# A change to a kernel

A Trainium2 kernel in raw Bass. Each change is traced through the code before it is run; then its result is given, and at the end why.

## The inputs

From the reference program:

~~~python
kernel_name = 'mk_seq_preln_d2_jaxref_r8_3b0ab9'
~~~

The reference program's inputs, by name, type and shape:

~~~text
L0_attn_x: float32 [8, 256, 256]
L0_attn_w_qkv: float32 [256, 768]
L0_attn_w_out: float32 [256, 256]
L0_attn_q_gamma: float32 [16]
L0_attn_k_gamma: float32 [16]
L0_ffn_router_w: float32 [16, 256]
L0_ffn_router_bias: float32 [16]
L0_ffn_Wu: float32 [16, 256, 128]
L0_ffn_Wg: float32 [16, 256, 128]
L0_ffn_Wd: float32 [16, 128, 256]
L0_ffn_Su: float32 [1, 256, 256]
L0_ffn_Sg: float32 [1, 256, 256]
L0_ffn_Sd: float32 [1, 256, 256]
L1_attn_w_q: float32 [256, 256]
L1_attn_w_kv: float32 [32, 256]
L1_attn_w_proj: float32 [256, 256]
L1_attn_b_proj: float32 [256]
L1_ffn_router_w: float32 [256, 32]
L1_ffn_router_bias: float32 [32]
L1_ffn_w_gate: float32 [32, 256, 128]
L1_ffn_w_up: float32 [32, 256, 128]
L1_ffn_w_down: float32 [32, 128, 256]
L1_ffn_sw_gate: float32 [256, 256]
L1_ffn_sw_up: float32 [256, 256]
L1_ffn_sw_down: float32 [256, 256]
~~~

## The kernel

This version passes the check below. Parts that the changes do not touch are left out, as marked.

~~~python
# ... lines 1 to 4 stand in the diff
F32R = mybir.dt.float32r
I32 = mybir.dt.int32
ALU = mybir.AluOpType
ACT = mybir.ActivationFunctionType
AX_X = mybir.AxisListType.X
P = 128
H = 256
FC = H // P
B, N = 8, 256
T = B * N
NT = T // P
TB = N // P
NH, HD = 16, 16
PAIRS = NH // 2
STK = 4 * HD
QUADS = PAIRS // 2
TRI = N + P
HV = 32
HALF_HEADS = NH // 2
NEG = -1e30
LN_EPS = 1e-5
# ... lines 26 to 28 left out
BLK = 512
# ... lines 30 to 35 left out
EXPERTS = (16, 32)
TOPK = (2, 8)
PAD = 16
REGION = P + T
# ... lines 40 to 42 left out
def row_width(layer):
    return H + 2 * EXPERTS[layer]
# ... lines 45 to 54 left out
class Chain:
    def __init__(self, sem, per_round):
        self.sem, self.per_round = sem, per_round
# ... lines 58 to 63 left out
    def wait(self, eng):
        eng.wait_ge(self.sem, self.base + self.n)
    def end(self):
        assert self.n == self.per_round, (self.n, self.per_round)
def wait(eng, sem, value):
    if isinstance(value, int) and value <= 0:
        return
    eng.wait_ge(sem, value)
# ... lines 72 to 80 left out
def passed(eng, sem):
    eng.sem_inc(sem, 1)
def split_passes(hi_a, lo_a, hi_b, lo_b):
    return ((hi_a, hi_b), (hi_a, lo_b), (lo_a, hi_b))
def prepare(nc, env, x_tiles, plain, weights, rope, tri_dram, dram):
    ident, ident_r, mask_r, sel_head, half_neg = (
# ... lines 87 to 89 left out
    with semaphores(nc) as make_sem, ExitStack() as ctx:
# ... lines 91 to 149 left out
        def _(act):
            for (dram, *_), raw, sem in zip(weights, raws, loaded):
                act.dma_start(raw[:], dram).then_inc(sem, 16)
            for (_, _, hi, _), raw, sem in zip(weights, raws, loaded):
                act.wait_ge(sem, 16)
                nc.scalar.activation(hi[:], raw[:], ACT.Copy).then_inc(hi_done, 1)
        @block.vector
        def _(dve):
# ... lines 158 to 164 left out
            nc.vector.tensor_tensor(sel_head[:], head[:, 0].unsqueeze(2).to_broadcast([P, NH, P]),
                                    head[:, 1].unsqueeze(2).to_broadcast([P, NH, P]), ALU.add).then_inc(rounded, 1)
            for i, ((_, _, hi, lo), raw, sem) in enumerate(zip(weights, raws, loaded)):
                dve.wait_ge(sem, 16)
                dve.wait_ge(hi_done, i + 1)
                nc.vector.tensor_tensor(lo[:], raw[:], hi[:].bitcast(F32), ALU.subtract).then_inc(lo_done, 1)
            dve.wait_ge(rope_loaded, 32)
            dve.wait_ge(gamma_loaded, 32)
            for t in range(TB):
                nc.vector.tensor_tensor(tab_c[:, t], gam[:], cs[:, 0, t].unsqueeze(1).to_broadcast([P, 2, HD]),
                                        ALU.mult)
                for a, b in ((0, half), (half, 0)):
                    last = nc.vector.tensor_tensor(
                        tab_s[:, t, :, a:a + half], gam[:, :, b:b + half],
                        cs[:, 1, t, a:a + half].unsqueeze(1).to_broadcast([P, 2, half]), ALU.mult)
            last.then_inc(tables_done, 1)
            dve.wait_ge(tri_loaded, 16)
            nc.vector.tensor_copy(env["tri_r"][:], tri[:]).then_inc(tables_done, 1)
# ... lines 183 to 189 stand in the diff
        wts["qkv_hi"], wts["qkv_lo"], wts["out_hi"], wts["out_lo"], wts["tab_c"], wts["tab_s"])
    bias = wts.get("bias")
    multi = layer == 0
    NK = NH if multi else 1
    QK = (NH + NK) * HD
# ... lines 195 to 198 left out
    NQ, NV = 3, 4
# ... lines 200 to 202 left out
    rounds = range(-3, B + 3 if front is None else B + 4)
    def live(s):
        return 0 <= s < B
    gs = [f"group{i}" for i in range(NF)]
    def group_turns(first, end):
# ... lines 208 to 217 stand in the diff
    exp_scale = HD ** -0.5 if multi else 1.0
    pre = f"a{layer}_"
    with semaphores(nc) as make_sem, ExitStack() as ctx:
        def sb(name, shape, dt=F32):
            return ctx.enter_context(nc.sbuf_tensor(pre + name, shape, dt))
        def pb(name, shape):
            return ctx.enter_context(nc.psum_tensor(pre + name, shape, F32))
        def sem(name):
            return make_sem(pre + name)
        stats = sb("stats", [P, TB, 6])
        mv = sb("mv", [P, TB, 2])
        var_eps = sb("var_eps", [P, TB])
# ... lines 230 to 255 stand in the diff
        probs = sb("probs", [P, NPB, 2, TRI])
        av_sb = [sb(f"av_sb{i}", [P, 2, N]) for i in range(2)]
        recip = sb("recip", [P, 2, TB, HALF_HEADS])
# ... lines 259 to 264 stand in the diff
            E = EXPERTS[layer]
            rows, xT, place_at, cum = front["rows"], front["xT"], front["place_at"], front["cum"]
            router, router_bias, const = front["router"], front["router_bias"], front["const"]
            tri_r, ones_r = env["tri_r"], env["ones_r"]
# ... lines 269 to 289 left out
            chosen_both = sb("chosen_both", [P, E])
            chT = sb("chT", [E, TB, P], F32R)
# ... lines 292 to 297 stand in the diff
        ps_p = pb("ps_p", [P, 512])
        t_out = [sem(f"t_out{i}") for i in range(2)]
        y_ready = sem("y_ready")
        yT_ps = sem("yT_ps")
# ... lines 302 to 305 left out
        var_ready = sem("var_ready")
        rstd_ready = sem("rstd_ready")
# ... lines 308 to 328 left out
        out_added = sem("out_added")
# ... lines 330 to 336 left out
        f_chT_ps = sem("f_chT_ps")
        f_ranks_ps = sem("f_ranks_ps")
# ... lines 339 to 344 stand in the diff
        waited_pool = sem("waited_pool")
        dve_ln = Chain(sem("dve_ln"), 1)
# ... lines 347 to 355 left out
        def turn_free(eng, name, s):
            wait(eng, t_out[bank(name, s)], place[name, s] // 2)
        def turn_done(eng, name, s):
            eng.wait_ge(t_out[bank(name, s)], place[name, s] // 2 + 1)
        def t_bank(name, s):
            return ps_t[bank(name, s)]
        def head_view(ap, t):
            return ap[:, t, :].rearrange("p (k h d) -> p k h d", k=2, d=HD)
        def table(tab, t, lo=0, hi=HD):
# ... lines 365 to 367 left out
        def copy_group(copy, s, i):
            t, g = divmod(i, NG)
            first, count, is_key = groups[g]
            src = t_bank(gs[i], s)[:, 0:count * P].rearrange("p (k n) -> p k n", n=P)
            cols = slice(t * P, (t + 1) * P)
            if is_key:
                at = first - PAIRS
# ... lines 375 to 377 left out
            last.then_inc(t_out[bank(gs[i], s)], 1)
# ... lines 379 to 392 left out
        def _(pe):
# ... lines 394 to 398 left out
                        last = nc.tensor.transpose(t_bank("yT", s)[:, c * N + t * P:c * N + (t + 1) * P],
                                                   y[:, t, c * P:(c + 1) * P], ident[:])
                last.then_inc(yT_ps, 1)
            def project(out, t, lo, hi, first):
                n = 0
                for c in range(FC):
                    for a, w in split_passes(yT_hi, yT_lo, wqkv_hi, wqkv_lo):
                        last = nc.tensor.matmul(out, a[:, c, t * P:(t + 1) * P], w[:, c, lo:hi],
                                                start=first and n == 0, stop=n == 3 * FC - 1,
                                                skip_group_check=True)
                        n += 1
                return last
# ... lines 411 to 427 left out
            def proj_group(s, n):
                i = group_order[n]
                t, g = divmod(i, NG)
                first, count, _ = groups[g]
# ... lines 432 to 461 left out
                    last = nc.tensor.transpose(t_bank("maxT", s)[:, i * P:(i + 1) * P].bitcast(F32R),
                                               max_stack[:, t].rearrange("p c h s -> p (c h s)"), ident_r[:])
                last.then_inc(maxT_ps, 1)
            def shifted_scores(s, j):
# ... lines 466 to 475 left out
                for hh, out in enumerate(banks):
                    last = nc.tensor.matmul(out[:, 0:TRI], sel_head[half_rows(hh), 2 * j + hh],
                                            maxT[half_rows(hh), 0:TRI], start=False, stop=True,
                                            skip_group_check=True)
# ... lines 480 to 498 left out
            def half_transpose(s, half):
                pe.wait_ge(av_out, 2 * s + half + 1)
                turn_free(pe, f"half{half}", s)
                for t in range(TB):
                    for g in range(2):
                        at = (2 * t + g) * P
# ... lines 505 to 540 left out
                        last = nc.tensor.transpose(t_bank("xT", m)[:, c * N + t * P:c * N + (t + 1) * P],
                                                   rows[:, TB * m + t, c * P:(c + 1) * P], ident[:])
# ... lines 543 to 548 left out
                        last = nc.tensor.matmul(t_bank("logits", m)[:, t * E:(t + 1) * E],
                                                xT[:, c, (TB * m + t) * P:(TB * m + t + 1) * P], router[:, c, :],
                                                start=t == 0 and c == 0, stop=c == FC - 1, skip_group_check=True)
# ... lines 552 to 556 left out
                    last = nc.tensor.transpose(t_bank("chT", m)[0:E, t * P:(t + 1) * P].bitcast(F32R),
                                               chosen_r[:, t], ident_r[:])
                last.then_inc(f_chT_ps, 1)
            def front_ranks(m):
# ... lines 561 to 569 left out
                nc.tensor.matmul(out[:, E:2 * E], ones_r[:], chosen_r[:, 0], start=False, stop=True,
                                 skip_group_check=True)
                for t in range(TB):
                    last = nc.tensor.matmul(out[:, (TB + t) * E:(TB + t + 1) * E], chT[:, t], tri_r[0:E, 0:E],
                                            start=False, stop=True, skip_group_check=True)
# ... lines 575 to 580 stand in the diff
                    if live(i):
                        scores(i, j)
# ... lines 583 to 613 left out
                    if j == 2 and fronted(i - 4):
# ... lines 615 to 620 stand in the diff
                act.wait_ge(yT_ps, s + 1)
# ... lines 622 to 625 left out
                nc.scalar.activation(yT_hi[:].rearrange("p c n -> p (c n)"), t_bank("yT", s)[:],
                                     ACT.Copy).then_inc(yT_hi_done, 1)
            def keep_qk(s, t):
                act.wait_ge(qk_ps, TB * s + t + 1)
                wait(act, rot_done, TB * (s - 1) + t + 1)
                if multi:
                    wait(act, ss_done, TB * (s - 1) + t + 1)
                    nc.scalar.activation(sq[:, t], ps_p[:, 0:QK], ACT.Square).then_inc(sq_done, 1)
                else:
                    wait(act, av_ps, QUADS * (s - NV + 1))
                    nc.scalar.activation(v[s % NV][:, t, 0, 0:HD], ps_p[:, QK:QK + VW], ACT.Copy)
                nc.scalar.activation(qk_raw[:, t], ps_p[:, 0:QK], ACT.Copy).then_inc(raw_done, 1)
            def copy_v(s):
# ... lines 639 to 641 left out
                wait(act, av_ps, QUADS * (s - NV + 1))
                nc.scalar.activation(v[s % NV][:, :, :, 0:HD],
                                     ps_p[:, 0:TB * VW].rearrange("p (t h d) -> p t h d", t=TB, d=HD),
                                     ACT.Copy).then_inc(v_done, 1)
            def stack_his(s, t):
# ... lines 647 to 649 left out
                nc.scalar.activation(k_stack(t)[:, :, :, 0], k_part(rotated, t),
                                     ACT.Copy).then_inc(stack_hi, 1)
# ... lines 652 to 666 left out
            def outputs(s, half):
                act.wait_ge(av_ps, QUADS * s + (half + 1) * QUADS // 2)
                wait(act, half_ps, 2 * s + half - 1)
                nc.scalar.activation(av_sb[half][:].rearrange("p g n -> p (g n)"), ps_av[:],
                                     ACT.Copy).then_inc(av_out, 1)
            def out_hi(s):
                act.wait_ge(oT_ps, s + 1)
                wait(act, out_ps, s)
                nc.scalar.activation(oT_hi[:].rearrange("p c n -> p (c n)"), t_bank("oT", s)[:],
                                     ACT.Copy).then_inc(oT_hi_done, 1)
            def ln_apply(s):
                if front is None:
                    return
                act.wait_ge(rstd_ready, s + 1)
                wait(act, yT_ps, s)
# ... lines 682 to 684 left out
                last.then_inc(y_ready, 1)
            def front_apply(m):
                act.wait_ge(f_rstd_ready, m + 1)
                for t in range(TB):
                    last = nc.scalar.activation(rows[:, TB * m + t, 0:H], x[:, TB * m + t], ACT.Identity,
                                                bias=f_shift[:, t:t + 1], scale=f_rstd[:, t:t + 1])
                last.then_inc(f_applied, 1)
            def front_xT(m):
                act.wait_ge(f_xT_ps, m + 1)
                nc.scalar.activation(xT[:, :, m * N:(m + 1) * N],
                                     t_bank("xT", m)[:].rearrange("p (c n) -> p c n", n=N),
                                     ACT.Copy).then_inc(t_out[bank("xT", m)], 1)
            def front_exp(m):
                act.wait_ge(f_logits_ps, m + 1)
                wait(act, f_scored, m)
                nc.scalar.activation(f_exp[:].rearrange("p t e -> p (t e)"), t_bank("logits", m)[:, 0:TB * E], ACT.Exp,
                                     scale=-1.0).then_inc(t_out[bank("logits", m)], 1)
            def front_chT(m):
                act.wait_ge(f_chT_ps, m + 1)
                wait(act, f_ranks_ps, m)
                nc.scalar.activation(chT[:].rearrange("e t p -> e (t p)"), t_bank("chT", m)[0:E, 0:TB * P],
# ... lines 706 to 715 stand in the diff
                            keep_group(done, n)
# ... lines 717 to 747 left out
        def _(dve):
            def ln_stats(s):
                dve_ln.start(s)
                wait(dve, y_ready, s)
# ... lines 752 to 767 left out
                nc.vector.tensor_tensor(yT_lo[:].rearrange("p c n -> p (c n)"), t_bank("yT", s)[:],
                                        yT_hi[:].rearrange("p c n -> p (c n)").bitcast(F32),
                                        ALU.subtract).then_inc(t_out[bank("yT", s)], 1)
# ... lines 771 to 856 left out
                nc.vector.tensor_tensor(oT_lo[:].rearrange("p c n -> p (c n)"), t_bank("oT", s)[:],
                                        oT_hi[:].rearrange("p c n -> p (c n)").bitcast(F32),
                                        ALU.subtract).then_inc(t_out[bank("oT", s)], 1)
# ... lines 860 to 931 left out
            def route_places(m):
# ... lines 933 to 936 left out
                nc.vector.tensor_tensor(cum[:], cum[:].bitcast(F32), chosen_both[:], ALU.add).then_inc(f_cum, 1)
# ... lines 938 to 942 left out
                last.then_inc(t_out[bank("ranks", m)], 1)
                turn_done(dve, "ranks", m)
                for t in range(TB):
                    last = nc.vector.max(place_top[:, t], places[:, t])
                step(last)
# ... lines 948 to 953 stand in the diff
                dve.wait_ge(bias_hi_done, 1)
                nc.vector.tensor_tensor(bias_lo[:], bias[0:1, :], bias_hi[:].bitcast(F32),
                                        ALU.subtract).then_inc(constants, 1)
                nc.vector.memset(group[:, :, GROUPS:], BIG)
                nc.vector.tensor_scalar(base_r[:], const[:, NT:NT + E].unsqueeze(1).to_broadcast([P, TB, E]),
                                        1.0 / P, None, ALU.mult).then_inc(constants, 1)
# ... lines 960 to 966 left out
            dve.wait_ge(constants, 1 if front is None else 3)
            nc.vector.tensor_copy(max_stack[:].rearrange("p t c h s -> p (t c h s)"),
                                  zero[:].to_broadcast([P, TB * P]))
            if front is not None:
                nc.vector.tensor_copy(cum[:], zero[:].to_broadcast([P, E])).then_inc(f_cum, 1)
# ... lines 972 to 974 left out
            for i in rounds:
                for j in range(PAIRS):
# ... lines 977 to 1012 left out
                    if j in (4, 6) and live(i + 2):
# ... lines 1014 to 1019 stand in the diff
            sp.wait_ge(env["late_loaded"], 16 * env["late_count"])
            if front is not None:
# ... lines 1022 to 1024 left out
        def _(pool):
            def ln_rstd(s):
                pool_ln.start(s)
                pool.wait_ge(var_ready, s + 1)
                wait(pool, y_ready, s)
                passed(pool, waited_pool)
                pool_ln.inc(nc.gpsimd.tensor_scalar(var_eps[:], mv[:, :, 1], LN_EPS, None, ALU.add))
                pool_ln.wait(pool)
                if front is None:
                    nc.gpsimd.tensor_tensor(rstd[:], var_eps[:], half_neg[:].to_broadcast([P, TB]),
                                            ALU.pow).then_inc(rstd_ready, 1)
# ... lines 1036 to 1039 left out
                nc.gpsimd.tensor_tensor(shift[:], neg_mean[:], rstd[:], ALU.mult).then_inc(rstd_ready, 1)
            def front_rstd(m):
# ... lines 1042 to 1044 left out
                passed(pool, waited_pool)
# ... lines 1046 to 1051 left out
                nc.gpsimd.tensor_tensor(f_shift[:], f_neg_mean[:], f_rstd[:], ALU.mult).then_inc(f_rstd_ready, 1)
            def ln_apply(s):
                if front is not None:
                    return
                pool.wait_ge(rstd_ready, s + 1)
                wait(pool, yT_ps, s)
# ... lines 1058 to 1061 left out
                nc.gpsimd.tensor_tensor(y[:], y[:], rstd[:].unsqueeze(2).to_broadcast([P, TB, H]),
                                        ALU.mult).then_inc(y_ready, 1)
            def turn_cos(s, t):
# ... lines 1065 to 1067 left out
                passed(pool, waited_pool)
# ... lines 1069 to 1073 left out
            def turn_sin(s, t):
                half = HD // 2
                for a, b in ((0, half), (half, 0)):
# ... lines 1077 to 1080 left out
                    else:
                        last = nc.gpsimd.tensor_tensor(all_heads(rot_s, t)[:, :, a:a + half],
                                                       all_heads(qk_raw, t)[:, :, b:b + half],
                                                       all_heads(tab_s, t)[:, :, a:a + half], ALU.mult)
                pool_rot.inc(last)
            def turn_sum(s, t):
                if not multi:
                    wait(pool, stack_lo, TB * (s - 1) + t + 1)
# ... lines 1089 to 1094 stand in the diff
                diagonal = probs[:, j % NPB].rearrange("p h (a k) -> p h a k", k=P)
                for a in (0, 2):
# ... lines 1097 to 1101 left out
            for i in rounds:
                for j in range(PAIRS):
# ... lines 1104 to 1108 left out
                    if live(i + 2):
# ... lines 1110 to 1118 left out
                        if j == 7:
                            turn_sum(i + 2, 1)
# ... lines 1121 to 1126 stand in the diff
                            if scattered % (TB * TOPK[layer]) == 0:
                                pool.wait_ge(f_placed, m + 1)
# ... lines 1129 to 1132 left out
def gates_top2(nc, dve, sb, ch, shifted, exp_done, logits, bias, gates, expo, chosen, E):
# ... lines 1134 to 1148 left out
    nc.vector.tensor_tensor(expo[:], logits, bc(lmax[:]), ALU.subtract).then_inc(shifted, 1)
    for t in range(NT):
        last = nc.vector.max(top[:, t], biased[:, t, 0:E])
# ... lines 1152 to 1154 left out
        last = nc.vector.match_replace(replaced[:, t], in_to_replace=top[:, t], in_values=biased[:, t],
                                       imm_value=-BIG)
# ... lines 1157 to 1168 left out
def scatter_rows(nc, front, layer, n):
    t, k = divmod(n, TOPK[layer])
    nc.gpsimd.indirect_dma_start(
# ... lines 1172 to 1181 stand in the diff
    dest_base = const[:, 0:NT]
    region_base = const[:, NT:NT + E]
    expert_col = const[0:E, NT + E:NT + E + 1]
    region_col = const[0:E, NT + E + 1:NT + E + 2]
    before = const[0:E, NT + E + 2:NT + E + 2 + E]
    block_row = const[0:E, NT + 2 * E + 2:NT + 2 * E + 2 + NB]
    U1, U2, D = 0, P, 4 * P
    with semaphores(nc) as make_sem, ExitStack() as ctx:
        def sb(name, shape, dt=F32):
            return ctx.enter_context(nc.sbuf_tensor(pre + name, shape, dt))
        def pb(name, shape):
# ... lines 1193 to 1205 stand in the diff
        place = sb("place", [P, NT, E])
        place_top = sb("place_top", [P, NT, 8])
# ... lines 1208 to 1220 left out
        ps_a = [pb(f"ps_a{i}", [P, BLK]) for i in range(2)]
        ps_b = [pb(f"ps_b{i}", [P, BLK]) for i in range(2)]
# ... lines 1223 to 1241 stand in the diff
        rank_ps = sem("rank_ps")
        count_ps = sem("count_ps")
# ... lines 1244 to 1261 left out
        def _(sp):
            sp.dma_start(ws[:], w_shared.rearrange("h p n -> p h n")).then_inc(shared_loaded, 16)
            for q in range(4):
                part = slice(q * E // 4, (q + 1) * E // 4)
                sp.dma_start(wres[:, part], w_all[part].rearrange("e p n -> p e n")).then_inc(wres_loaded, 16)
# ... lines 1267 to 1281 stand in the diff
                for k in range(K):
                    n = t * K + k
                    wait(pool, scattered[n % 2], 16 * (n // 2))
                    nc.gpsimd.indirect_dma_start(
                        out=rows[:, :], out_offset=bass.IndirectOffsetOnAxis(ap=place_at[:, t, k:k + 1], axis=0),
                        in_=X[:, t], in_offset=None).then_inc(scattered[n % 2], 16)
            for i in range(2):
# ... lines 1289 to 1310 stand in the diff
                if i == 0:
                    pe.wait_ge(shared_loaded, 16)
                wait(pe, hid_done, i - 1)
                for at, ps, done in ((U1, ps_a[p], a_ps), (U2, ps_b[p], b_ps)):
# ... lines 1315 to 1326 left out
            def ranks():
# ... lines 1328 to 1330 left out
                for t in range(NT - 1):
                    n = NT - 1 - t
                    last = nc.tensor.matmul(
                        ps_r[:, (t + 1) * E:NT * E].rearrange("p (t e) -> p t e", e=E), ones_r[:],
                        chosen_r[:, t].unsqueeze(1).to_broadcast([P, n, E]), start=False, stop=t == NT - 2,
                        skip_group_check=True)
# ... lines 1337 to 1341 left out
            def table():
                pe.wait_ge(blocks_done, 1)
                nc.tensor.matmul(ps_l[0:E, 8:9], before, blocks[:], start=True, stop=True,
                                 skip_group_check=True).then_inc(first_ps, 1)
                pe.wait_ge(lists_done, 1)
# ... lines 1347 to 1358 stand in the diff
            table()
            for i in range(NU):
                down(i)
                if i + 2 < NU:
# ... lines 1363 to 1372 stand in the diff
                act.wait_ge(a_ps, i + 1)
                wait(act, hid_done, i - 1)
                nc.scalar.activation(act_out[i % 2][:], ps_a[i % 2][:], ACT.Silu).then_inc(act_done, 1)
        @block.vector
        def _(dve):
# ... lines 1378 to 1414 stand in the diff
            chosen_f = chosen_r[:].bitcast(F32)
            steps = gates_top2(nc, dve, sb, chain, shifted, scored, logits, bias, gates, scores, chosen, E)
# ... lines 1417 to 1426 left out
            nc.vector.tensor_tensor(dests, order[cur][:, :, PAD - 1:PAD - 1 + E],
                                    dest_base.unsqueeze(2).to_broadcast([P, NT, E]), ALU.add).then_inc(rows_done, 1)
# ... lines 1429 to 1450 left out
            nc.vector.tensor_tensor(lists[:, NB:2 * NB], owned[:], start[:], ALU.mult).then_inc(lists_done, 1)
# ... lines 1452 to 1465 left out
def finish(nc, env, layer, moe, dram, front):
    x, ident, tab, wres = env["x"], env["ident"], env["tab"], env["wres"]
    ones_r = env["ones_r"]
    const, xT, cum, ws = moe["const"], front["xT"], front["cum"], front["ws"]
    w_all = dram["experts"]
    E, K, NB = EXPERTS[layer], TOPK[layer], block_count(layer)
# ... lines 1472 to 1474 left out
    before = const[0:E, NT + E + 2:NT + E + 2 + E]
    block_row = const[0:E, NT + 2 * E + 2:NT + 2 * E + 2 + NB]
    U1, U2, D = 0, P, 4 * P
    with semaphores(nc) as make_sem, ExitStack() as ctx:
        def sb(name, shape, dt=F32):
            return ctx.enter_context(nc.sbuf_tensor(pre + name, shape, dt))
        def pb(name, shape):
            return ctx.enter_context(nc.psum_tensor(pre + name, shape, F32))
        def sem(name):
            return make_sem(pre + name)
# ... lines 1485 to 1496 left out
        ps_a = [pb(f"ps_a{i}", [P, BLK]) for i in range(2)]
        ps_b = [pb(f"ps_b{i}", [P, BLK]) for i in range(2)]
        ps_d = pb("ps_d", [P, TPB, H])
        ps_l = pb("ps_l", [P, 512])
# ... lines 1501 to 1532 left out
        def _(pe):
# ... lines 1534 to 1550 left out
            def table():
                nc.tensor.matmul(ps_l[0:E, 0:2], cum[:], ones_r[:, 0:2], start=True, stop=True,
                                 skip_group_check=True).then_inc(count_ps, 1)
                pe.wait_ge(blocks_done, 1)
                nc.tensor.matmul(ps_l[0:E, 8:9], before, blocks[:], start=True, stop=True,
                                 skip_group_check=True).then_inc(first_ps, 1)
                pe.wait_ge(lists_done, 1)
                nc.tensor.matmul(ps_r[:, 0:2 * NB], ones[:], lists[:], start=True, stop=True,
                                 skip_group_check=True).then_inc(tab_ps, 1)
# ... lines 1560 to 1609 left out
def expert_blocks(nc, env, layer, dram, out=None, front=None):
    x, ident, tab, wres = env["x"], env["ident"], env["tab"], env["wres"]
    rows, parts = dram["rows"], dram["parts"]
    E, K, RW, NB = EXPERTS[layer], TOPK[layer], row_width(layer), block_count(layer)
# ... lines 1614 to 1616 left out
    with semaphores(nc) as make_sem, ExitStack() as ctx:
        def sb(name, shape, dt=F32):
            return ctx.enter_context(nc.sbuf_tensor(pre + name, shape, dt))
        def pb(name, shape):
            return ctx.enter_context(nc.psum_tensor(pre + name, shape, F32))
        def sem(name):
            return make_sem(pre + name)
        xg = [sb(f"xg{i}", [P, RW]) for i in range(NX)]
        dest = [sb(f"dest{i}", [P, 1], I32) for i in range(NY)]
        xT = [sb(f"xT{i}", [P, H]) for i in range(2)]
# ... lines 1627 to 1641 left out
        xT_done = sem("xT_done")
# ... lines 1643 to 1658 left out
        def _(sp):
            at = []
# ... lines 1661 to 1742 left out
        def _(dve):
# ... lines 1744 to 1764 left out
            for t in range(NT):
# ... lines 1766 to 1772 left out
                nc.vector.tensor_tensor(x[:, t], part[:, 0:H], x[:, t], ALU.add).then_inc(summed, 1)
# ... lines 1774 to 1784 left out
def layers(nc, a, out):
    with ExitStack() as ctx:
        def sb(name, shape, dt=F32, to=ctx):
            return to.enter_context(nc.sbuf_tensor(name, shape, dt))
        env = {
            "x": sb("x", [P, NT, H]), "ident": sb("ident", [P, P]), "half_neg": sb("half_neg", [P, 1]),
            "tri_r": sb("tri_r", [P, P], F32R), "ones_r": sb("ones_r", [P, P], F32R),
            "tab": sb("tab", [1, 2 * max(block_count(layer) for layer in range(2))], I32),
        }
        dram = [{
            "rows": nc.dram_tensor(f"rows{layer}", (E * REGION, row_width(layer)), F32).ap(),
            "parts": nc.dram_tensor(f"parts{layer}", (T * TOPK[layer], H), F32).ap(),
# ... lines 1797 to 1799 left out
        moe = []
        for layer, E in enumerate(EXPERTS):
            cols = a[f"moe_const{layer}"].shape[1]
            m = {"router": sb(f"router{layer}", [P, FC, E]), "router_bias": sb(f"router_bias{layer}_sb", [P, E]),
                 "const": sb(f"moe_const{layer}_sb", [P, cols])}
            plain += [(m["router"][:], a[f"router{layer}"].rearrange("(c p) n -> p c n", p=P)),
                      (m["router_bias"][:], a[f"router_bias{layer}"].partition_broadcast(P)),
                      (m["const"][:], a[f"moe_const{layer}"])]
# ... lines 1808 to 1820 stand in the diff
            w["tab_s"] = sb(f"tab_s{layer}", tab_shape, F32, to)
            for name, cols in (("qkv", 3 * H if layer == 0 else H + 2 * HD), ("out", H)):
                hi, lo = (sb(f"{name}{layer}_{part}", [P, FC, cols], F32R, to) for part in ("hi", "lo"))
# ... lines 1824 to 1826 left out
        env["empty"] = sb("empty", [P, max(row_width(0), row_width(1))], F32, attn0)
        plain += [(wts[1]["bias"][:], a["b_proj"].partition_broadcast(P)),
                  (wts[1]["tab_c"][:], a["xpos_cos"].rearrange("(t p) n -> p t n", p=P)),
                  (wts[1]["tab_s"][:], a["xpos_sin"].rearrange("(t p) n -> p t n", p=P))]
# ... lines 1831 to 1842 stand in the diff
                     "place_at": sb("f_place_at", [P, NT, 8], I32, late), "cum": sb("f_cum", [P, E], F32R, late),
                     "router": moe[1]["router"], "router_bias": moe[1]["router_bias"], "const": moe[1]["const"],
                     "table": dram[1]["rows"],
# ... lines 1846 to 1848 left out
            env["wres"] = sb("wres1", [P, E, WCOLS], F32, late)
# ... lines 1850 to 1879 left out
def place_constants(layer):
    import numpy as np
    E, K, NB = EXPERTS[layer], TOPK[layer], block_count(layer)
# ... lines 1883 to 1921 left out
~~~

## The check

Each version is built for the chip and then run in the instruction-level simulator with its race detector on. The run must end, and the outputs must be finite and agree with the reference within bounds. A version can fail by a data race, a semaphore race, a deadlock, NaN or inf, wrong values, a read of memory that it has not written, or a refusal by the build. The simulator fills memory that was never written with NaN and refuses most reads of bytes that still belong to an earlier tile.

## Change 1, to the kernel above

~~~diff
--- before.py
+++ after.py
@@ -1,4 +1,5 @@
 from contextlib import ExitStack, contextmanager
+import math
 import concourse.bass as bass
 from concourse import mybir
 F32 = mybir.dt.float32
@@ -183,7 +184,7 @@
             dve.wait_ge(tables_done, 2)
             dve.wait_ge(lo_done, len(weights))
             dve.wait_ge(rounded, 1)
-def attention(nc, env, layer, wts, front=None):
+def attention(nc, env, layer, wts, front=None, ahead_of_moe=None):
     x, ident, ident_r, mask_r, sel_head, half_neg = (
         env["x"], env["ident"], env["ident_r"], env["mask_r"], env["sel_head"], env["half_neg"])
     wqkv_hi, wqkv_lo, wout_hi, wout_lo, tab_c, tab_s = (
@@ -208,10 +209,18 @@
         return [(gs[group_order[n]], 1) for j in range(first, end) for n in group_slots[j]]
     def front_turn(name, lag):
         return [] if front is None else [(name, lag)]
+    moe_pe = {} if ahead_of_moe is None else {
+        (B, 2): ["x0"], (B, 3): ["x1"], (B, 4): ["l0", "x2"], (B, 5): ["l1", "x3"], (B, 6): ["l2"], (B, 7): ["x4", "l3"],
+        (B + 1, 0): ["x5", "l4"], (B + 1, 1): ["l5"], (B + 1, 3): ["x6"], (B + 1, 5): ["l6"], (B + 2, 2): ["x7"],
+        (B + 2, 3): ["l7"]}
+    moe_stats_at = [] if ahead_of_moe is None else [(B, m) for m in range(B - 2)] + [(B + 1, 0), (B + 2, 0)]
+    def moe_turns(i, first, end):
+        return [(name, int(name[1]) - i) for j in range(first, end) for name in moe_pe.get((i, j), [])]
     turns = [(name, i + lag) for i in rounds for name, lag in (
-        [("maxT", -1), ("yT", 2)] + front_turn("chT", -4) + [("half1", -2)] + group_turns(0, 3)
-        + front_turn("ranks", -4) + [("oT", -2)] + group_turns(3, 5) + front_turn("xT", -3) + group_turns(5, 6)
-        + front_turn("logits", -3) + group_turns(6, 7) + [("half0", -1)] + group_turns(7, 8)) if live(i + lag)]
+        [("maxT", -1), ("yT", 2)] + moe_turns(i, 0, 2) + front_turn("chT", -4) + [("half1", -2)] + group_turns(0, 3)
+        + moe_turns(i, 2, 3) + front_turn("ranks", -4) + [("oT", -2)] + group_turns(3, 5) + moe_turns(i, 3, 6)
+        + front_turn("xT", -3) + group_turns(5, 6) + front_turn("logits", -3) + group_turns(6, 7) + [("half0", -1)]
+        + moe_turns(i, 6, 8) + group_turns(7, 8)) if live(i + lag)]
     place = {turn: n for n, turn in enumerate(turns)}
     def bank(name, s):
         return place[name, s] % 2
@@ -230,26 +239,40 @@
         rstd = sb("rstd", [P, TB])
         neg_mean = sb("neg_mean", [P, TB])
         shift = sb("shift", [P, TB])
-        y = sb("y", [P, TB, H])
+        if ahead_of_moe is None:
+            homes = {}
+        else:
+            m_rows, m_xT, m_logits = ahead_of_moe["rows"], ahead_of_moe["xT"], ahead_of_moe["logits"]
+            held_rows, held_xT = m_rows[:].rearrange("p t n -> p (t n)"), m_xT[:].rearrange("p c n -> p (c n)")
+            homes = {"qk_raw": (held_rows, 0), "rot_c": (held_rows, TB * QK), "rot_s": (held_rows, 2 * TB * QK),
+                     "masked": (held_rows, 3 * TB * QK), "rotated": (held_xT, 0),
+                     "sq": (held_xT, TB * QK), "y": (held_xT, 2 * TB * QK), "v0": (held_xT, 2 * TB * QK + TB * H)}
+        def wide(name, shape):
+            if name not in homes:
+                return sb(name, shape)
+            home, at = homes[name]
+            flat, names = home[:, at:at + math.prod(shape[1:])], "abc"[:len(shape) - 1]
+            return flat.rearrange(f"p ({' '.join(names)}) -> p {' '.join(names)}", **dict(zip(names, shape[1:])))
         yT_hi = sb("yT_hi", [P, FC, N], F32R)
+        y = wide("y", [P, TB, H])
         yT_lo = sb("yT_lo", [P, FC, N], F32R)
-        sq = sb("sq", [P, TB, QK])
+        sq = wide("sq", [P, TB, QK])
         ss = sb("ss", [P, TB, NH + NK])
         ss_eps = sb("ss_eps", [P, TB, NH + NK])
         rs = sb("rs", [P, TB, NH + NK])
         rs_step = sb("rs_step", [P, TB, NH + NK])
-        qk_raw = sb("qk_raw", [P, TB, QK])
-        rot_c = sb("rot_c", [P, TB, QK])
-        rot_s = sb("rot_s", [P, TB, QK])
-        rotated = sb("rotated", [P, TB, QK])
+        qk_raw = wide("qk_raw", [P, TB, QK])
+        rot_c = wide("rot_c", [P, TB, QK])
+        rot_s = wide("rot_s", [P, TB, QK])
+        rotated = wide("rotated", [P, TB, QK])
         pieces = NH // 2 + (NK // 2 if multi else 1)
         stack = sb("stack", [P, TB, pieces * P], F32R)
         qT = [sb(f"qT{i}", [P, PAIRS, N], F32R) for i in range(NQ)]
         kT = [sb(f"kT{i}", [P, PAIRS if multi else 1, N], F32R) for i in range(NQ)]
         zero = sb("zero", [P, 1])
-        v = [sb(f"v{i}", [P, TB, NK, HV]) for i in range(NV)]
+        v = [wide(f"v{i}", [P, TB, NK, HV]) for i in range(NV)]
         ahead = sb("ahead", [P, TRI])
-        masked = sb("masked", [P, 2, 2, TRI])
+        masked = wide("masked", [P, 2, 2, TRI])
         neg_max = sb("neg_max", [P, TB, NH])
         max_stack = sb("max_stack", [P, TB, 2, 2 * NH, 2], F32R)
         maxT = sb("maxT", [P, TRI], F32R)
@@ -259,6 +282,11 @@
         o = sb("o", [P, TB, NH, HD])
         oT_hi = sb("oT_hi", [P, FC, N], F32R)
         oT_lo = sb("oT_lo", [P, FC, N], F32R)
+        if ahead_of_moe is not None:
+            m_stats = sb("m_stats", [P, NT, 6])
+            m_mv = sb("m_mv", [P, NT, 2])
+            m_var_eps = sb("m_var_eps", [P, NT])
+            m_rstd = sb("m_rstd", [P, NT])
         if front is not None:
             bias_hi = sb("bias_hi", [1, H], F32R)
             bias_lo = sb("bias_lo", [1, H], F32R)
@@ -292,6 +320,7 @@
             base_r = sb("base_r", [P, TB, E], F32R)
             places = sb("place", [P, TB, E])
             place_top = sb("place_top", [P, TB, 8])
+        m_E = EXPERTS[0]
         ring = pb("ring", [P, 4, 512])
         ps_av = pb("ps_av", [P, 512])
         ps_t = [pb(f"ps_t{i}", [P, 512]) for i in range(2)]
@@ -339,6 +368,13 @@
         f_cum = sem("f_cum")
         f_placed = sem("f_placed")
         shared_loaded = sem("shared_loaded")
+        m_stats_done = sem("m_stats_done")
+        m_var_ready = sem("m_var_ready")
+        m_eps_done = sem("m_eps_done")
+        m_rstd_ready = sem("m_rstd_ready")
+        m_applied = sem("m_applied")
+        m_xT_ps = sem("m_xT_ps")
+        m_logits_ps = sem("m_logits_ps")
         bias_hi_done = sem("bias_hi_done")
         constants = sem("constants")
         waited_dve = sem("waited_dve")
@@ -575,6 +611,26 @@
                 last.then_inc(f_ranks_ps, 1)
             def fronted(m):
                 return front is not None and live(m)
+            def moe_transpose(m):
+                pe.wait_ge(m_applied, m + 1)
+                turn_free(pe, f"x{m}", m)
+                for c in range(FC):
+                    for t in range(TB):
+                        last = nc.tensor.transpose(t_bank(f"x{m}", m)[:, c * N + t * P:c * N + (t + 1) * P],
+                                                   m_rows[:, TB * m + t, c * P:(c + 1) * P], ident[:])
+                last.then_inc(m_xT_ps, 1)
+            def moe_logits(m):
+                if m == 0:
+                    pe.wait_ge(env["late_loaded"], 16 * env["late_count"])
+                turn_done(pe, f"x{m}", m)
+                turn_free(pe, f"l{m}", m)
+                for t in range(TB):
+                    for c in range(FC):
+                        last = nc.tensor.matmul(t_bank(f"l{m}", m)[:, t * m_E:(t + 1) * m_E],
+                                                m_xT[:, c, (TB * m + t) * P:(TB * m + t + 1) * P],
+                                                ahead_of_moe["router"][:, c, :], start=t == 0 and c == 0,
+                                                stop=c == FC - 1, skip_group_check=True)
+                last.then_inc(m_logits_ps, 1)
             pe.wait_ge(constants, 2 if front is None else 4)
             for i in rounds:
                 for j in range(PAIRS):
@@ -615,6 +671,11 @@
                         front_ranks(i - 4)
                     if j == 6 and live(i - 1):
                         half_transpose(i - 1, 0)
+                    for name in moe_pe.get((i, j), []):
+                        if name[0] == "x":
+                            moe_transpose(int(name[1]))
+                        else:
+                            moe_logits(int(name[1]))
         @block.scalar
         def _(act):
             def y_hi(s):
@@ -706,10 +767,25 @@
                                      ACT.Copy).then_inc(t_out[bank("chT", m)], 1)
             def fronted(m):
                 return front is not None and live(m)
+            def moe_xT(m):
+                act.wait_ge(m_xT_ps, m + 1)
+                nc.scalar.activation(m_xT[:, :, m * N:(m + 1) * N],
+                                     t_bank(f"x{m}", m)[:].rearrange("p (c n) -> p c n", n=N),
+                                     ACT.Copy).then_inc(t_out[bank(f"x{m}", m)], 1)
+            def moe_keep_logits(m):
+                act.wait_ge(m_logits_ps, m + 1)
+                nc.scalar.activation(m_logits[:, TB * m:TB * (m + 1)].rearrange("p t e -> p (t e)"),
+                                     t_bank(f"l{m}", m)[:, 0:TB * m_E],
+                                     ACT.Copy).then_inc(t_out[bank(f"l{m}", m)], 1)
             if front is not None:
                 nc.scalar.activation(bias_hi[:], bias[0:1, :], ACT.Copy).then_inc(bias_hi_done, 1)
             for i in rounds:
                 for j in range(PAIRS):
+                    for name in moe_pe.get((i, j - 1) if j else (i - 1, PAIRS - 1), []):
+                        if name[0] == "x":
+                            moe_xT(int(name[1]))
+                        else:
+                            moe_keep_logits(int(name[1]))
                     done = i if j == 0 else i + 1
                     if live(done):
                         for n in copy_slots[j]:
@@ -948,6 +1024,21 @@
                 nc.vector.tensor_copy(place_at[:, TB * m:TB * (m + 1)], place_top[:]).then_inc(f_placed, 1)
             def fronted(m):
                 return front is not None and live(m)
+            def moe_stats(m):
+                dve.wait_ge(out_added, m + 1)
+                for t in range(TB * m, TB * m + TB):
+                    last = nc.vector.bn_stats(m_stats[:, t], x[:, t])
+                last.then_inc(m_stats_done, 1)
+                dve.wait_ge(m_stats_done, m + 1)
+                for t in range(TB * m, TB * m + TB):
+                    last = nc.vector.bn_aggr(m_mv[:, t], m_stats[:, t])
+                last.then_inc(m_var_ready, 1)
+            def moe_apply(m):
+                dve.wait_ge(m_rstd_ready, m + 1)
+                for t in range(TB * m, TB * m + TB):
+                    last = nc.vector.tensor_scalar(m_rows[:, t, 0:H], x[:, t], m_mv[:, t, 0:1], m_rstd[:, t:t + 1],
+                                                   ALU.subtract, ALU.mult)
+                last.then_inc(m_applied, 1)
             ln_stats(0)
             if front is not None:
                 dve_route.start(0)
@@ -1014,6 +1105,10 @@
                         sum_squares(i + 2, (j - 4) // 2)
                     if j == 6 and live(i + 2):
                         rms_rstd(i + 2)
+                    if (i, j) in moe_stats_at:
+                        moe_stats(moe_stats_at.index((i, j)))
+                    if (i, j - 1) in moe_stats_at:
+                        moe_apply(moe_stats_at.index((i, j - 1)))
             dve.wait_ge(out_added, B)
         @block.sync
         def _(sp):
@@ -1089,6 +1184,13 @@
                 pool_rot.wait(pool)
                 nc.gpsimd.tensor_tensor((rot_c if multi else rotated)[:, t], rot_c[:, t], rot_s[:, t],
                                         ALU.add).then_inc(rot_done, 1)
+            def moe_rstd(m):
+                two = slice(TB * m, TB * m + TB)
+                pool.wait_ge(m_var_ready, m + 1)
+                nc.gpsimd.tensor_scalar(m_var_eps[:, two], m_mv[:, two, 1], LN_EPS, None, ALU.add).then_inc(m_eps_done, 1)
+                pool.wait_ge(m_eps_done, m + 1)
+                nc.gpsimd.tensor_tensor(m_rstd[:, two], m_var_eps[:, two], half_neg[:].to_broadcast([P, TB]),
+                                        ALU.pow).then_inc(m_rstd_ready, 1)
             def cut(s, j):
                 pool.wait_ge(exp_done, PAIRS * s + j + 1)
                 passed(pool, waited_pool)
@@ -1121,6 +1223,8 @@
                             pool_rot.end()
                     if live(i - 1):
                         cut(i - 1, j)
+                    if (i, j) in moe_stats_at:
+                        moe_rstd(moe_stats_at.index((i, j)))
                     if front is not None and (i, j) >= (4, 4):
                         for _ in range(2 if i <= B else 1):
                             m = scattered // (TB * TOPK[layer])
@@ -1172,10 +1276,11 @@
         out=front["table"][:, :],
         out_offset=bass.IndirectOffsetOnAxis(ap=front["place_at"][:, t, k:k + 1], axis=0),
         in_=front["rows"][:, t], in_offset=None).then_inc(front["scattered"][n % IN_FLIGHT], 16)
-def dispatch(nc, env, layer, moe, dram):
-    x, ident, half_neg, tab, wres = env["x"], env["ident"], env["half_neg"], env["tab"], env["wres"]
+def dispatch(nc, env, layer, moe, dram, ready):
+    x, tab, wres = env["x"], env["tab"], env["wres"]
+    X, xT, logits = ready["rows"], ready["xT"], ready["logits"][:]
     tri_r, ones_r = env["tri_r"], env["ones_r"]
-    const, bias, router = moe["const"], moe["router_bias"], moe["router"]
+    const, bias = moe["const"], moe["router_bias"]
     rows, w_all, w_shared = dram["rows"], dram["experts"], dram["shared"]
     E, K, RW, NB = EXPERTS[layer], TOPK[layer], row_width(layer), block_count(layer)
     pre = f"d{layer}_"
@@ -1193,13 +1298,7 @@
             return ctx.enter_context(nc.psum_tensor(pre + name, shape, F32))
         def sem(name):
             return make_sem(pre + name)
-        X = sb("rows", [P, NT, RW])
-        xT = sb("xT", [P, FC, T])
         ws = sb("ws", [P, 2, WCOLS])
-        stats = [sb(f"stats{i}", [P, TB, 6]) for i in range(2)]
-        mv = [sb(f"mv{i}", [P, TB, 2]) for i in range(2)]
-        var_eps = [sb(f"var_eps{i}", [P, TB]) for i in range(2)]
-        rstd = [sb(f"rstd{i}", [P, TB]) for i in range(2)]
         scores = sb("scores", [P, NT, E])
         chosen_r = sb("chosen_r", [P, NT, E], F32R)
         order = [sb(f"order{i}", [P, NT, PAD + E]) for i in range(2)]
@@ -1223,19 +1322,8 @@
         ps_d = pb("ps_d", [P, TPB, H])
         ps_l = pb("ps_l", [P, 512])
         ps_r = pb("ps_r", [P, 512])
-        logits = ps_l[:, 0:NT * E].rearrange("p (t e) -> p t e", e=E)
         shared_loaded = sem("shared_loaded")
         wres_loaded = sem("wres_loaded")
-        stats_done = sem("stats_done")
-        var_ready = sem("var_ready")
-        eps_done = sem("eps_done")
-        rstd_ready = sem("rstd_ready")
-        y_ready = sem("y_ready")
-        yT_ps = sem("yT_ps")
-        xT_done = sem("xT_done")
-        l_ps = sem("l_ps")
-        waited_dve = sem("waited_dve")
-        waited_pool = sem("waited_pool")
         shifted = sem("shifted")
         scored = sem("scored")
         chosen_done = sem("chosen_done")
@@ -1267,15 +1355,6 @@
             sp.wait_ge(wres_loaded, 64)
         @block.gpsimd
         def _(pool):
-            for s in range(B):
-                p = s % 2
-                pool.wait_ge(var_ready, s + 1)
-                wait(pool, y_ready, s - 1)
-                passed(pool, waited_pool)
-                nc.gpsimd.tensor_scalar(var_eps[p][:], mv[p][:, :, 1], LN_EPS, None, ALU.add).then_inc(eps_done, 1)
-                pool.wait_ge(eps_done, s + 1)
-                nc.gpsimd.tensor_tensor(rstd[p][:], var_eps[p][:], half_neg[:].to_broadcast([P, TB]),
-                                        ALU.pow).then_inc(rstd_ready, 1)
             pool.wait_ge(rows_done, 1)
             pool.wait_ge(placed, 1)
             for t in range(NT):
@@ -1289,22 +1368,6 @@
                 pool.wait_ge(scattered[i], 16 * K * NT // 2)
         @block.tensor
         def _(pe):
-            def transpose(s):
-                pe.wait_ge(y_ready, s + 1)
-                wait(pe, xT_done, s - 1)
-                for c in range(FC):
-                    for t in range(TB):
-                        last = nc.tensor.transpose(ps_a[s % 2][:, c * N + t * P:c * N + (t + 1) * P],
-                                                   X[:, TB * s + t, c * P:(c + 1) * P], ident[:])
-                last.then_inc(yT_ps, 1)
-            def project(s):
-                pe.wait_ge(xT_done, s + 1)
-                for t in range(TB * s, TB * s + TB):
-                    for c in range(FC):
-                        last = nc.tensor.matmul(ps_l[:, t * E:(t + 1) * E], xT[:, c, t * P:(t + 1) * P],
-                                                router[:, c, :], start=t == 0 and c == 0, stop=c == FC - 1,
-                                                skip_group_check=True)
-                last.then_inc(l_ps, 1)
             def up(i):
                 half, blk = divmod(i, NBLK)
                 p, tokens = i % 2, slice(blk * BLK, (blk + 1) * BLK)
@@ -1347,12 +1410,6 @@
                 pe.wait_ge(placed, 1)
                 nc.tensor.matmul(ps_r[:, 0:2 * NB], ones[:], lists[:], start=True, stop=True,
                                  skip_group_check=True).then_inc(tab_ps, 1)
-            transpose(0)
-            for s in range(B):
-                if s + 1 < B:
-                    transpose(s + 1)
-                project(s)
-            pe.wait_ge(xT_done, B)
             up(0)
             up(1)
             ranks()
@@ -1363,10 +1420,6 @@
                     up(i + 2)
         @block.scalar
         def _(act):
-            for s in range(B):
-                act.wait_ge(yT_ps, s + 1)
-                nc.scalar.activation(xT[:, :, s * N:(s + 1) * N],
-                                     ps_a[s % 2][:].rearrange("p (c n) -> p c n", n=N), ACT.Copy).then_inc(xT_done, 1)
             act.wait_ge(shifted, 1)
             nc.scalar.activation(scores[:], scores[:], ACT.Exp).then_inc(scored, 1)
             for i in range(NU):
@@ -1378,37 +1431,10 @@
             def step(ins):
                 chain.inc(ins)
                 chain.wait(dve)
-            def statistics(s):
-                p = s % 2
-                wait(dve, y_ready, s - 1)
-                for t in range(TB):
-                    last = nc.vector.bn_stats(stats[p][:, t], x[:, TB * s + t])
-                last.then_inc(stats_done, 1)
-                dve.wait_ge(stats_done, s + 1)
-                passed(dve, waited_dve)
-                for t in range(TB):
-                    last = nc.vector.bn_aggr(mv[p][:, t], stats[p][:, t])
-                last.then_inc(var_ready, 1)
-            def apply(s):
-                p = s % 2
-                dve.wait_ge(rstd_ready, s + 1)
-                for t in range(TB):
-                    last = nc.vector.tensor_scalar(X[:, TB * s + t, 0:H], x[:, TB * s + t], mv[p][:, t, 0:1],
-                                                   rstd[p][:, t:t + 1], ALU.subtract, ALU.mult)
-                last.then_inc(y_ready, 1)
             chain.start(0)
             nc.vector.memset(ones[:], 1.0)
             for o in order:
                 step(nc.vector.memset(o[:, :, 0:PAD], 0.0))
-            statistics(0)
-            statistics(1)
-            apply(0)
-            for s in range(B):
-                if s + 1 < B:
-                    apply(s + 1)
-                if s + 2 < B:
-                    statistics(s + 2)
-            dve.wait_ge(l_ps, B)
             chosen = order[0][:, :, PAD:PAD + E]
             gates = X[:, :, H:RW].rearrange("p t (e two) -> p t e two", two=2)[:, :, :, 0]
             dests = X[:, :, H:RW].rearrange("p t (e two) -> p t e two", two=2)[:, :, :, 1].bitcast(I32)
@@ -1808,13 +1834,17 @@
             moe.append(m)
         env["x_loaded"] = ctx.enter_context(nc.semaphore("x_loaded"))
         env["late_loaded"] = ctx.enter_context(nc.semaphore("late_loaded"))
-        attn1, attn0 = ExitStack(), ExitStack()
+        attn1, attn0, moe0 = ExitStack(), ExitStack(), ExitStack()
         env["ident_r"] = sb("ident_r", [P, P], F32R, attn1)
         env["mask_r"] = sb("mask_r", [P, P], F32R, attn1)
         env["sel_head"] = sb("sel_head", [P, NH, P], F32R, attn1)
         wts, weights = [{}, {}], []
         wts[1]["bias"] = sb("bias", [P, H], F32, attn1)
         for layer, to in ((1, attn1), (0, attn0)):
+            if layer == 0:
+                shared = {"rows": sb("m_rows", [P, NT, row_width(0)], F32, moe0), "xT": sb("m_xT", [P, FC, T], F32, moe0),
+                          "logits": sb("m_logits", [P, NT, EXPERTS[0]], F32, moe0),
+                          "router": moe[0]["router"]}
             w = wts[layer]
             tab_shape = [P, TB, 2, HD] if layer == 0 else [P, TB, H + HD]
             w["tab_c"] = sb(f"tab_c{layer}", tab_shape, F32, to)
@@ -1831,12 +1861,13 @@
         env["late_count"] = len(plain) + len(EXPERTS)
         prepare(nc, env, a["x"].rearrange("b (t p) n -> p (b t) n", p=P), plain, weights, (a["rope_cos"], a["rope_sin"], a["q_gamma"], a["k_gamma"],
                                           wts[0]["tab_c"], wts[0]["tab_s"]), a["tri"], dram)
-        attention(nc, env, 0, wts[0])
+        attention(nc, env, 0, wts[0], ahead_of_moe=shared)
         attn0.close()
         with nc.sbuf_tensor("wres0", [P, EXPERTS[0], WCOLS], F32) as wres:
             env["wres"] = wres
-            dispatch(nc, env, 0, moe[0], dram[0])
+            dispatch(nc, env, 0, moe[0], dram[0], shared)
             expert_blocks(nc, env, 0, dram[0])
+        moe0.close()
         E = EXPERTS[1]
         with ExitStack() as late:
             front = {"rows": sb("f_rows", [P, NT, row_width(1)], F32, late), "xT": sb("f_xT", [P, FC, T], F32, late),
~~~

### Trace

1. The hunks in order.
- `import math`; `attention` gains `ahead_of_moe`.
- `moe_pe`, `moe_stats_at` and `moe_turns` are new; `turns` interleaves the names x0..x7 and l0..l7 over the two banks `ps_t`.
- `wide` places qk_raw, rot_c, rot_s and masked in `m_rows`, and rotated, sq, y and v0 in `m_xT`.
- Added are m_stats, m_mv, m_var_eps and m_rstd, plus seven semaphores.
- PE gets `moe_transpose` and `moe_logits`; ACT gets `moe_xT` and `moe_keep_logits`; DVE gets `moe_stats` and `moe_apply`; Pool gets `moe_rstd`.
- `dispatch` loses layer norm, transposes, router matmuls and their waits, and reads logits from SBUF.
- `layers` adds stack `moe0` between attn1 and attn0.

2. Do the homes fit? Layer 0 has QK = 32*16 = 512, so TB*QK = 1024. In `m_rows`, 16*288 = 4608 elements: qk_raw 0..1024, rot_c ..2048, rot_s ..3072, masked 3072 + 2*2*384 = 4608, which is the exact end. In `m_xT`, 4096 elements: rotated ..1024, sq ..2048, y ..2560, v0 ..3584. None overlap. The `rearrange` splits a contiguous free run, so partitions stay in dim 0.

3. Space. During attention 0 the shared buffers add 18432 + 16384 + 1024 = 35840 bytes. The homes remove 5*4096 + 6144 + 2048 + 4096 = 32768. The m_ tensors add 384 + 128 + 64 + 64 = 640. The net is +3712 bytes. A count of the visible tensors (x 16 KiB, stack 16, qT 24, kT 24, the other v 12, sel_head 8, weights about 25, probs 3 per NPB) lands below 208 KiB, but NPB and some sizes are left out, so it is an estimate. The stacks open as attn1, moe0, attn0 and close as attn0, moe0, last-in first-out.

4. Does `moe_apply` overwrite live attention data? It writes elements 576m..576m+544. m=0 runs at (8,1) over qk_raw. Sample 7 is rotated at round i+2 = 7, so i = 5, and `rot_done` follows `pool_rot.wait`; DVE needs that result for the scaling of sample 7 before its scores. m=5 at (8,6) writes 2880..3424, across rot_s and masked. Scores of sample 7 are in round 7, and maxT of sample 7 is the first turn of round 8. The exact DVE lines on masked are left out, but `neg_max` for sample 7 must precede that maxT. The order holds on what is printed.

5. Does `moe_xT` overwrite live data? m=0 at ACT (8,3) writes 0..256 and 2048..2304, over rotated and y. The last y is read by yT of sample 7 in round 5, and `y_hi` waits `yT_ps`. m=2 writes 2560..2816, inside v0. v0 serves samples 0 and 4 only; `outputs(4, 1)` made ACT wait `av_ps` to 4*4+4 = 20 long before. sq is reached through `ss_done`. Sample 7 uses v3, which has its own tensor.

6. Turn order. Round 8 gives maxT7, half1(6), x0, oT6, x1, l0, x2, l1, x3, half0(7), l2, x4, l3. PE runs the moe entries at the end of each slot, and the printed half0 at j == 6 comes before l2. Round 9 gives x5, l4, l5, half1(7), oT7, x6, l6; round 10 gives x7, l7. The slots of half1 and oT are left out; the list needs half1 at j = 2 and oT at j = 3.

7. Could the two banks deadlock? x1 at (8,3) is two turns after x0, released by ACT at the start of (8,3). l0 waits for oT6's release on DVE. x2 needs x1, released at ACT (8,4). l1 and x3 at (8,5) need l0 and x2, released at ACT (8,5). half0(7) needs l1 and l2 needs x3, both at ACT (8,6). l3 needs l2, at ACT (8,7). x5 and l4 at (9,0) need x4 and l3, which ACT takes at (9,0) through `(i - 1, PAIRS - 1)`. l7 at (10,3) needs x7 at ACT (10,3), then ACT (10,4) keeps it. Every release awaits only PE's preceding slot.

8. The statistics chain. At (8,0) `moe_stats(0)` waits out_added 1; Pool runs `moe_rstd(0)` after `cut(7, 0)`; DVE applies at (8,1); PE transposes at (8,2). m=5 is stats (8,5), apply (8,6), x5 (9,0). m=7 is stats (10,0), apply (10,1), x7 (10,2). Is out_added 8 reached at (10,0)? oT7 is in round 9, and the rounds already ran to 10 in the earlier version, which suits a final add at its start; that line is left out. Pool's pow waits `m_eps_done`; bn_aggr waits `m_stats_done`.

9. Operands. `m_mv` and `m_rstd` scalars are both fp32 [P,1]. Pool touches SBUF only. Each logits bank takes 32 fp32 columns, with `start` on its first matmul only. The Trainium skill's PSUM page says such a matmul clears the whole bank's written bits on the quadrants it touches, so later columns overwrite. ACT then releases the bank. PE waits the complete `16 * late_count` before the router is read.

10. Neighbours in `dispatch`. `dve.wait_ge(l_ps, B)` and `pe.wait_ge(xT_done, B)` go. Who orders the new producers? m_xT is waited by PE in `turn_done(pe, f"x{m}", m)`, and m_rows(7) through `m_applied`. The ACT write of m_logits(7) increments `t_out`, and no later turn waits on it, so only the end of the attention block separates it from `gates_top2`. The PSUM page also warns that an increment on a nop does not prove completion, while a drain does. An all-engine barrier described as drain plus wait across the five engines would order it. `dve.wait_ge(out_added, B)` at the end leaves some doubt whether the author relied on that barrier.

11. The removed `passed(dve, waited_dve)` has no counterpart in `moe_stats` or `moe_rstd`. No printed wait uses that semaphore, and each new wait has one producing engine and an exact running count.

12. Values. The normalisation is the same mean-subtract and multiply. `expo = logits - lmax` now has both inputs in SBUF, starting at partition 0. Columns H:RW of the rows are still written in `dispatch` before its scatter, which waits `rows_done`.

13. Weighing. No certain fault follows from the printed lines. The riskiest new access is the `gates_top2` read of m_logits(7), ordered by the end of the attention block; next come the reused homes, closed in part by the waits on `rot_done`, `av_ps` and `yT_ps`. Hidden slots for half1, oT and the out add could still upset it. The forecast is a pass with moderate confidence.

Verdict before the run: it passes the check (chance of passing: 66 in 100).

### Result

The version passed the check. It also gave the right result on a Trainium2 chip.

## Why change 1 passed

A near version failed with a data race:

~~~text
RaceCondition: Single-core race (core 0)
READ(router0) without proper synchronization with prior op WRITE(router0) that updates late_loaded to 16, but this READ only waited on late_loaded >= 0. The prior op is SDMA packets on HWDGE queue of SP (qSPDynamicHW) engines 0,1,2,3,4,5,6,7,8,9,10,11,12,13,14,15 (#5 on engine 0).
Prior Instruction I-57 :  SP DMACopy out=[dt.float32@router0_set:[[32, 128], [16, 2], [1, 16]]] in=[dt.float32@in_router0_set:[[16, 128], [2048, 2], [1, 16]]] queue=qSPDynamicHW mode=Copy oob_is_err=True cce_op=AluOpType.bypass single_packet=False ant_dge_precooked=True  update:S[late_loaded]+=16
[cut]
~~~

From that version to this one:

~~~diff
--- before.py
+++ after.py
@@ -621,4 +621,6 @@
                 last.then_inc(m_xT_ps, 1)
             def moe_logits(m):
+                if m == 0:
+                    pe.wait_ge(env["late_loaded"], 16 * env["late_count"])
                 turn_done(pe, f"x{m}", m)
                 turn_free(pe, f"l{m}", m)
~~~

`moe_logits` moves the router matmuls of layer 0 from `dispatch` into `attention`. The router is loaded by DMA from the SP queue. In the old place the reads came after `sp.wait_ge(env["late_loaded"], 16 * env["late_count"])` and the end of the attention block. PE now reads `ahead_of_moe["router"][:, c, :]` inside that block, where SP's wait holds back SP only.

The line that keeps it right is `pe.wait_ge(env["late_loaded"], 16 * env["late_count"])` under `if m == 0`. PE issues `moe_logits(0)` first, so one wait covers all eight calls. The near version lacks exactly these two lines. Its message names `READ(router0)` against I-57, the SP DMACopy into `router0_set` that adds 16 to `late_loaded`, and says the read waited only on `late_loaded >= 0`. The cut message does not name the reader; it is likely PE's first matmul in `moe_logits(0)`.

The deciding rule comes from the message and the code: a read needs its own engine to be ordered after the load's completion, here by a wait on the load's semaphore. The Trainium skill's DMA page adds that DMAs in flight on one semaphore can fill each other's count. Since `late_count` loads share `late_loaded`, the full total is what is waited for.

The trace in hindsight. The forecast was right. Step 9 holds the deciding fact: "PE waits the complete `16 * late_count` before the router is read". It gets one sentence, and step 13 ranks another access as riskiest, so the risk was closed but not weighed.

Step 7 is false in "Every release awaits only PE's preceding slot": l0 and l6 follow the turns of oT6 and oT7, which DVE releases after `oT_lo`, and that subtract reads ACT's `oT_hi`. Step 11 overstates in "each new wait has one producing engine": the new `turn_free` and `turn_done` calls wait on `t_out`, which both ACT and DVE increment, and their counts stay exact through the order of the turns.

The recounted sizes (4608, 4096, +3712 bytes) and the turn order agree with the code. Steps 3, 4, 6 and 8 rested in part on left-out lines. The pass settles for the checker the doubts over space, the reused homes, the final out add and the read of m_logits(7) across the block's end.

To carry over. When reads of a DMA-loaded tensor move to an earlier block, find the wait that covered them in the old place and check that the new reading engine waits for, or inherits from an engine that waited for, the full count of that load's semaphore before its first read. A wait on SP at the end of the same block does not cover PE's reads inside it.
